# A change to a kernel

A Trainium2 kernel in raw Bass. Each change is traced through the code before it is run; then its result is given, and at the end why.

## The inputs

From the reference program:

~~~python
kernel_name = 'mk_conv_seq_d2_conv_nchw128_r2_345388'
~~~

The reference program's inputs, by name, type and shape:

~~~text
x: float32 [8, 64, 64, 64]
L0_conv_gn_g: float32 [64]
L0_conv_gn_b: float32 [64]
L0_conv_ciw: float32 [64, 64]
L0_conv_cib: float32 [64]
L0_conv_pe: float32 [1000, 64]
L0_conv_ln1g: float32 [64]
L0_conv_ln1b: float32 [64]
L0_conv_wq: float32 [64, 64]
L0_conv_bq: float32 [64]
L0_conv_wk: float32 [64, 64]
L0_conv_bk: float32 [64]
L0_conv_wv: float32 [64, 64]
L0_conv_bv: float32 [64]
L0_conv_win: float32 [192, 64]
L0_conv_bin_: float32 [192]
L0_conv_wout: float32 [64, 64]
L0_conv_bout: float32 [64]
L0_conv_ln2g: float32 [64]
L0_conv_ln2b: float32 [64]
L0_conv_w1: float32 [128, 64]
L0_conv_b1: float32 [128]
L0_conv_w2: float32 [128, 64]
L0_conv_b2: float32 [128]
L0_conv_w3: float32 [64, 128]
L0_conv_b3: float32 [64]
L0_conv_cow: float32 [64, 64]
L0_conv_cob: float32 [64]
L1_conv_w1: float32 [64, 64, 3, 3]
L1_conv_b1: float32 [64]
L1_conv_w2: float32 [64, 64, 3, 3]
L1_conv_b2: float32 [64]
~~~

## The kernel

This version passes the check below. Parts that the changes do not touch are left out, as marked.

~~~python
import concourse.bass as bass
from concourse import mybir
from contextlib import ExitStack
B, C, HW = 8, 64, 64
HEADS = 8
HD = C // HEADS
HID = 2 * C
PIX = HW * HW
TILE = 2 * HW
TILES = PIX // TILE
PAIRS = B // 2
P = 2 * C
SLOTS = HW // 2 + 1
PADW = HW + 2
STEPS = 3
H_STEP = 1.0 / 3.0
TAPS = 3
PRODS = 4
DUO = HW // 2
# ... lines 20 to 23 left out
def wait(eng, sem, n):
    if isinstance(n, int) and n <= 0:
        return
    eng.wait_ge(sem, n)
def setup_weights(nc, d, top):
    with ExitStack() as ctx:
        def sb(name, shape, dt=F32):
            return ctx.enter_context(nc.sbuf_tensor(name, shape, dt))
        def ps(name, shape):
            return ctx.enter_context(nc.psum_tensor(name, shape, F32))
        def sem(name):
            return ctx.enter_context(nc.semaphore(name))
# ... lines 36 to 49 left out
        cw2 = sb("cw2", [C, TAPS * TAPS, 2, C])
# ... lines 51 to 58 left out
        convf = sb("convf", [P, 2, TAPS, P])
        convu = sb("convu", [P, 2, PRODS, P])
        outer = sb("outer", [P, 2, P])
        xst = top["xs"][:, :, :, :].rearrange("p b s w -> p (b s w)")
# ... lines 63 to 75 left out
        core_loaded, rest_loaded, pe_done, dve_done = sem("core_loaded"), sem("rest_loaded"), sem("pe_done"), sem("dve_done")
        taps_loaded, cw2_done, taps_mm, convf_zero = sem("taps_loaded"), sem("cw2_done"), sem("taps_mm"), sem("convf_zero")
        convf_out, outer_done, sides_done, scaled = sem("convf_out"), sem("outer_done"), sem("sides_done"), sem("scaled")
        whi_done, wlo_done, wcat_act = sem("whi_done"), sem("wlo_done"), sem("wcat_act")
        xin = [sem(f"xin{p}") for p in range(PAIRS)]
        rs_ready, beta_moved = sem("rs_ready"), sem("beta_moved")
# ... lines 82 to 89 left out
        core = [
            (win[:, :, :], d["L0_conv_win"].rearrange("(t o) i -> o t i", t=3)),
            (top["consts"][:, :], d["consts"][:, 0:K_GRP]), (group[:, :], d["consts"][:, K_GRP:K_END]),
            (wout2[:, :, :], twice("L0_conv_wout")), (cow2[:, :, :], twice("L0_conv_cow")),
            (pen[:, :], d["L0_conv_pe"][0:B, :]),
            (wqkv[:, 0, :], d["L0_conv_wq"]), (wqkv[:, 1, :], d["L0_conv_wk"]), (wqkv[:, 2, :], d["L0_conv_wv"]),
# ... lines 96 to 101 left out
        rest = [(top["cols"][C * k:C * k + C, 0:1], column("L0_conv_ln2g")) for k in range(2)]
# ... lines 103 to 106 left out
        rest += [(top["cols"][:, col:col + 1], column(name)) for col, name in ((2, "L0_conv_b1"), (3, "L0_conv_b2"))]
        rest += [(top["cols"][C * k:C * k + C, col:col + 1], column(name)) for k in range(2) for col, name in
                 ((1, "L0_conv_bout"), (4, "L0_conv_cob"), (6, "L1_conv_b1"), (7, "L1_conv_b2"))]
        taps = [(cw[k][:, :, :], d[f"L1_conv_w{k + 1}"].rearrange("o i a b -> o i (a b)")) for k in range(2)]
        all_core, all_rest = 16 * len(core), 16 * len(rest)
        at = {}
        block = ctx.enter_context(nc.Block())
        def x_pair(p):
            return d["x"][2 * p:2 * p + 2].rearrange("b c h w -> (b c) (h w)")
        blocks = [(ky, a, b, slot) for ky in range(TAPS) for a in range(2) for b in range(2) for slot in range(2)
# ... lines 117 to 123 stand in the diff
                    .then_inc(cw2_done, 1)
            act.wait_ge(taps_mm, k + 1)
            act.wait_ge(convf_zero, k + 1)
            for ky, a, b, slot in blocks:
                ra, rb = slice(C * a, C * a + C), slice(C * b, C * b + C)
                act.activation(convf[ra, slot, :, rb], pt[3 + ky][ra, 0:TAPS * C].rearrange("p (t o) -> p t o", t=TAPS),
# ... lines 130 to 153 stand in the diff
            n = [0]
            def link(ins, name=None):
                n[0] += 1
                ins.then_inc(dve_done, 1)
                dve.wait_ge(dve_done, n[0])
                if name:
                    at[name] = n[0]
            def gn_chunks():
# ... lines 162 to 173 left out
            def low_weights(i):
                dve.wait_ge(wcat_act, i + 1)
                link(dve.scalar_tensor_tensor(top["wcat_lo"][0:C, i, :], wall[:, :], ga[:, i:i + 1],
                                              top["wcat_hi"][0:C, i, :].bitcast(F32), ALU.mult, ALU.subtract))
            link(dve.memset(ones1[:, :], 1.0))
            link(dve.memset(gexp[:, :], -0.5))
            link(dve.memset(top["half"][:, :], -0.5))
# ... lines 181 to 186 left out
            for k, col in enumerate((LN1B, BQ, BK, BV)):
# ... lines 188 to 191 left out
            for k in range(2):
                half = slice(C * k, C * k + C)
                link(dve.tensor_copy(top["woutT"][half, half], pt[1][half, 0:C]))
# ... lines 195 to 206 left out
            for k in range(2):
                cols = slice(C * (k + 1), C * (k + 2))
                link(dve.tensor_copy(basis[:, cols].rearrange("p (e h) -> p e h", h=HEADS),
# ... lines 210 to 218 left out
            link(dve.tensor_scalar(top["w1T"][:, :], w1raw[:, :], top["cols"][:, 0:1], None, ALU.mult))
# ... lines 220 to 222 left out
            link(dve.tensor_tensor(top["cols"][:, 4:5], pt[2][:, 0:1], top["cols"][:, 4:5], ALU.add))
            link(dve.tensor_tensor(top["cols"][:, 2:3], pt[2][:, 8:9], top["cols"][:, 2:3], ALU.add))
            link(dve.tensor_scalar(top["cols"][:, 8:9], top["cols"][:, 7:8], H_STEP, None, ALU.mult), "small")
# ... lines 226 to 253 left out
        def _(sp):
            for dst, src in core[0::2]:
                sp.dma_start(dst, src).then_inc(core_loaded, 16)
            for p in range(PAIRS):
                sp.dma_start(xst[:, PIX * p:PIX * (p + 1)], x_pair(p)).then_inc(xin[p], 16)
            sp.dma_start(top["xt"][:, :, :], d["x"].rearrange("b c h w -> c b (h w)")[:, :, 0:TILE])\
                .then_inc(top["xt_in"], 16)
            sp.wait_ge(dve_done, at["beta"])
            for part, weights in enumerate((top["wcat_hi"], top["wcat_lo"])):
                sp.dma_start(weights[C:C + 1, :, :].bitcast(F32), beta[:, part, :].bitcast(F32)).then_inc(beta_moved, 16)
            sp.wait_ge(beta_moved, 32)
        @block.scalar
        def _(act):
            for dst, src in core[1::2]:
                act.dma_start(dst, src).then_inc(core_loaded, 16)
            act.wait_ge(taps_loaded, 16 * len(taps))
            for k in range(2):
                conv_weights_act(act, k)
            act.wait_ge(dve_done, at["ga"])
            for i in range(B):
                act.activation(top["wcat_hi"][0:C, i, :], wall[:, :], ACT.Identity, scale=ga[:, i:i + 1])\
                    .then_inc(wcat_act, 1)
        @block.gpsimd
        def _(pool):
            for dst, src in taps:
                pool.dma_start(dst, src).then_inc(taps_loaded, 16)
            for dst, src in rest:
                pool.dma_start(dst, src).then_inc(rest_loaded, 16)
            for k in range(2):
                conv_weights_pool(pool, k)
            pool.wait_ge(dve_done, at["gvar"])
            pool.tensor_tensor(ga[:, :], gvar[:, :], gexp[:, :], ALU.pow).then_inc(rs_ready, 1)
        @block.tensor
        def _(pe):
            def need(name):
# ... lines 289 to 340 left out
def attention_block(nc, d, top):
    with ExitStack() as ctx:
        def sb(name, shape, dt=F32):
            return ctx.enter_context(nc.sbuf_tensor(name, shape, dt))
        def ps(name, shape):
            return ctx.enter_context(nc.psum_tensor(name, shape, F32))
        def sem(name):
            return ctx.enter_context(nc.semaphore(name))
        N = PAIRS * TILE
        S = B * B * HEADS
# ... lines 351 to 381 left out
        xhi_done, xlo_done, rows_zeroed = sem("xhi_done"), sem("xlo_done"), sem("rows_zeroed")
        xr_in = [sem("xr_in0"), sem("xr_in1")]
        qkv_mm, scoresT_mm, scores_mm, av_mm = sem("qkv_mm"), sem("scoresT_mm"), sem("scores_mm"), sem("av_mm")
        z1_mm, cen2_mm, g_mm, var2_mm = sem("z1_mm"), sem("cen2_mm"), sem("g_mm"), sem("var2_mm")
        rstd2_mm, a_mm, out_mm = sem("rstd2_mm"), sem("a_mm"), sem("out_mm")
        raw_out, scoresT_out, z_out, z1_out = sem("raw_out"), sem("scoresT_out"), sem("z_out"), sem("z1_out")
        sq2_out, cen2_out, exp_out, gelu_out = sem("sq2_out"), sem("cen2_out"), sem("exp_out"), sem("gelu_out")
        stats_done, tiny_done, smax_done, shift_done = sem("stats_done"), sem("tiny_done"), sem("smax_done"), sem("shift_done")
        den_done, rden_done, qkv_done, p1_dve = sem("den_done"), sem("rden_done"), sem("qkv_done"), sem("p1_dve")
        p2_dve, tn2_done, gated_done, x_done = sem("p2_dve"), sem("tn2_done"), sem("gated_done"), sem("x_done")
        var2_done = sem("var2_done")
        rstd1_done, rstd2_done, attn_done = sem("rstd1_done"), sem("rstd2_done"), sem("attn_done")
        p1_pool, p2_pool = sem("p1_pool"), sem("p2_pool")
        ident, center = top["consts"][:, K_ID:K_ID + P], top["consts"][:, K_CEN:K_CEN + P]
        cmean = top["consts"][:, K_MEAN:K_MEAN + P]
        cols = top["cols"]
# ... lines 398 to 400 left out
        xs = top["xs"]
        def upto(n):
            return min(n, TILES) if isinstance(n, int) else n
        def p1_product(eng, k, i, es=slice(0, HD)):
# ... lines 405 to 462 left out
        tkeep_out = sem("tkeep_out")
# ... lines 464 to 466 left out
        def pe_g(pe, t, k, e):
            if e == 1:
                wait(pe, shift_done, upto(t + 2))
            half = slice(C * e, C * e + C)
            pe.matmul((b6, b3)[e][:, :], top["w2T"][half, :], z1[k][half, :], start=True, stop=True).then_inc(g_mm, 1)
# ... lines 472 to 485 left out
        rrep_done = sem("rrep_done")
        def pe_a(pe, t, e):
# ... lines 488 to 492 left out
            half = slice(C * e, C * e + C)
            pe.matmul((b4, b6)[e][:, :], top["w1T"][half, :], tn2[half, :], start=True, stop=True).then_inc(a_mm, 1)
# ... lines 495 to 498 left out
        def pe_cow(pe, t, k, e):
            if isinstance(t, int):
                wait(pe, x_done, 4 * t)
            half = slice(C * e, C * e + C)
# ... lines 503 to 509 left out
        def act_xhi(act, t):
            act.wait_ge(xt_in, 16 * (t + 1))
            wait(act, qkv_mm, 4 * t)
            act.activation(top["xt_hi"][0:C, :, :], top["xt"][:, :, :], ACT.Identity).then_inc(xhi_done, 1)
        def pool_xlo(pool, t):
            pool.wait_ge(xhi_done, t + 1)
            wait(pool, xlo_done, 2 * t)
            for half in range(2):
                imgs = slice(half * B // 2, (half + 1) * B // 2)
                pool.tensor_tensor(top["xt_lo"][0:C, imgs, :], top["xt"][:, imgs, :],
                                   top["xt_hi"][0:C, imgs, :].bitcast(F32), ALU.subtract).then_inc(xlo_done, 1)
# ... lines 521 to 529 left out
        def act_scores_t(act, t):
            wait(act, scoresT_mm, t + 1)
            wait(act, scores_mm, t)
            act.activation(scoresT[:, :, :].rearrange("p a b -> p (a b)"), b2[:, :], ACT.Identity).then_inc(scoresT_out, 1)
        def act_keep(act, t, k):
            wait(act, raw_out, 4 * (t + 1))
            wait(act, z1_mm, t)
            act.activation(tkeep[:, :, :], traw[k][:, :, :], ACT.Identity).then_inc(tkeep_out, 1)
        def act_z(act, t):
            wait(act, av_mm, t + 1)
            wait(act, z1_mm, t)
            act.activation(z[:, :], b4[:, :], ACT.Identity).then_inc(z_out, 1)
        def act_z1(act, t, k):
            wait(act, z1_mm, t + 1)
            act.activation(z1[k][:, :], b6[:, :], ACT.Identity, bias=cols[:, 1:2]).then_inc(z1_out, 1)
        def act_center(act, t):
# ... lines 546 to 549 left out
            act.activation(cen2[:, :], b4[:, :], ACT.Identity).then_inc(cen2_out, 1)
        def act_exp(act, t):
# ... lines 552 to 554 left out
            act.activation(exps[:, :], shifted[:, :], ACT.Exp, scale=float(HD) ** -0.5).then_inc(exp_out, 1)
        def act_gelu(act, t, e):
            wait(act, g_mm, 2 * t + e + 1)
            wait(act, gated_done, 2 * t + e - 1)
            act.activation(gel[e][:, :], (b6, b3)[e][:, :], ACT.Gelu, bias=cols[:, 3:4]).then_inc(gelu_out, 1)
        def dve_softmax_max(dve, t):
            wait(dve, scores_mm, t + 1)
            wait(dve, rden_done, t)
            view = b3[:, :].rearrange("p (i j h) -> p i h j", i=B, j=B)
            dve.tensor_reduce(smax[:, :].rearrange("p (i h) -> p i h", i=B), view, AX.X, ALU.max).then_inc(smax_done, 1)
# ... lines 565 to 570 left out
        def dve_softmax_sum(dve, t):
            wait(dve, exp_out, t + 1)
            wait(dve, rden_done, t)
            dve.tensor_reduce(den[:, :].rearrange("p (i h) -> p i h", i=B),
                              exps[:, :].rearrange("p (i j h) -> p i h j", i=B, j=B), AX.X, ALU.add).then_inc(den_done, 1)
# ... lines 576 to 584 left out
        def dve_var1(dve, t, step):
            if step == 0:
                wait(dve, stats_done, B * (t + 1))
                wait(dve, rstd1_done, t)
                dve.tensor_tensor(tiny[:, 0, :], st1[:, :, 1], st1[:, :, 4], ALU.subtract).then_inc(tiny_done, 1)
                dve.tensor_tensor(tiny[:, 1, :], st1[:, :, 2], st1[:, :, 5], ALU.add).then_inc(tiny_done, 1)
            if step == 1:
# ... lines 592 to 594 left out
                dve.tensor_scalar(tiny[:, 1, :], tiny[:, 1, :], 1.0 / C, 1e-5, ALU.mult, ALU.add).then_inc(tiny_done, 1)
            if step == 2:
                wait(dve, tiny_done, 5 * t + 4)
                dve.tensor_tensor(tiny[:, 3, :], tiny[:, 2, :], tiny[:, 1, :], ALU.add).then_inc(tiny_done, 1)
        def dve_qkv(dve, t, k):
# ... lines 600 to 602 left out
            for i in range(B):
                dve.scalar_tensor_tensor(qkv[k][:, i, :], raw[k][:, i, :], rstd1[:, i:i + 1], top["brep"][:, :],
                                         ALU.mult, ALU.add).then_inc(qkv_done, 1)
        def dve_p1(dve, t, k, images):
# ... lines 607 to 610 left out
            p1_product(dve, k, ND, slice(0, HD // 2)).then_inc(p1_dve, 1)
# ... lines 612 to 621 left out
        def dve_var2(dve, t):
            wait(dve, var2_mm, t + 1)
            wait(dve, rstd2_done, t)
            dve.tensor_scalar(var2[:, :], b4[:, ::C], 1e-5, None, ALU.add).then_inc(var2_done, 1)
# ... lines 626 to 630 left out
        def dve_gated(dve, t, e):
# ... lines 632 to 634 left out
            dve.scalar_tensor_tensor(gated[e][:, :], (b4, b6)[e][:, :], cols[:, 2:3], gel[e][:, :], ALU.add, ALU.mult)\
                .then_inc(gated_done, 1)
        def dve_x(dve, t, k, e, rs=(0, 1)):
            if isinstance(t, int):
                dve.wait_ge(xr_in[k], 32 * ((t - k) // 2 + 1))
            else:
                dve.wait_ge(xr_in[k], (t - k) * 16 + 32)
            wait(dve, out_mm, 2 * t + e + 1)
# ... lines 643 to 649 stand in the diff
            wait(pool, tiny_done, 5 * t + 5)
            wait(pool, qkv_done, B * t)
            pool.tensor_tensor(rstd1[:, :], tiny[:, 3, :], top["half"][:, :], ALU.pow).then_inc(rstd1_done, 1)
        def pool_attn(pool, t):
            wait(pool, rden_done, t + 1)
            wait(pool, p2_dve, ND * t)
            wait(pool, p2_pool, NP * t)
            r = rden[:, :].rearrange("p (i h) -> p i h", i=B).unsqueeze(2).broadcast_to([P, B, B, HEADS])
# ... lines 658 to 664 left out
        def pool_rstd2(pool, t):
            wait(pool, var2_done, t + 1)
            wait(pool, rrep_done, t)
            pool.tensor_tensor(rstd2[:, :], var2[:, :], top["half"][:, :], ALU.pow).then_inc(rstd2_done, 1)
        def pool_p1(pool, t, k):
            wait(pool, qkv_done, B * (t + 1))
            wait(pool, scoresT_mm, t)
            for i in range(ND, B):
                p1_product(pool, k, i, slice(HD // 2 if i == ND else 0, HD)).then_inc(p1_pool, 1)
        def sp_xt(sp, t):
            wait(sp, xlo_done, 2 * t)
            src = x_flat[:, :, bass.ds(t * TILE, TILE)]
            sp.dma_start(top["xt"][:, :, :], src).then_inc(xt_in, 16)
        def sp_xr(sp, t, k):
            wait(sp, x_done, 4 * (t - 1))
            for r in range(2):
                half = slice(C * (1 - r), C * (1 - r) + C)
                sp.dma_start(xr[k][half, :, :],
                             x_rows[:, :, bass.ds(2 * t + r, 1), :].rearrange("c b r w -> c b (r w)")).then_inc(xr_in[k], 16)
        def pe_iteration(pe, t, k, new, mid, cur, old, last):
# ... lines 685 to 700 left out
            if cur:
# ... lines 702 to 705 left out
            if cur:
# ... lines 707 to 710 left out
            if cur:
# ... lines 712 to 715 left out
        def act_iteration(act, t, k, new, mid, cur, old, last):
# ... lines 717 to 736 left out
        def dve_iteration(dve, t, k, new, mid, cur, old, last):
# ... lines 738 to 741 left out
            if cur:
# ... lines 743 to 753 left out
            if last:
                dve_x(dve, t - 2, k, 0, (0,))
# ... lines 756 to 758 left out
            for step in range(3):
                if new:
                    dve_var1(dve, t + 2, step)
                if last:
                    dve_x(dve, t - 2, k, *((0, (1,)), (1, (0,)), (1, (1,)))[step])
# ... lines 764 to 768 left out
            if cur:
                dve_var2(dve, t)
        def pool_iteration(pool, t, k, new, mid, cur, old, last):
# ... lines 772 to 775 left out
            if cur:
# ... lines 777 to 783 left out
        def sp_iteration(sp, t, k, new, mid, cur, old, last):
            if not isinstance(t, int) or t + 4 < TILES:
                sp_xt(sp, t + 4)
            if cur:
                sp_xr(sp, t, k)
        def run(eng, iteration):
            def peeled(t):
                exists = [0 <= u < TILES for u in (t + 2, t + 1, t, t - 1, t - 2)]
                iteration(eng, t, t % 2, *exists)
            first, last = 4, TILES - 4
            for t in range(-2, first):
                peeled(t)
            with eng.Fori(first // 2, last // 2) as pair:
                for k in range(2):
                    iteration(eng, pair * 2 + k, k, True, True, True, True, True)
            for t in range(last, TILES + 2):
                peeled(t)
        block = ctx.enter_context(nc.Block())
        @block.tensor
        def _(pe):
            run(pe, pe_iteration)
        @block.scalar
        def _(act):
            act_xhi(act, 0)
            run(act, act_iteration)
        @block.vector
# ... lines 810 to 815 stand in the diff
            run(pool, pool_iteration)
        @block.sync
        def _(sp):
            sp_xt(sp, 1)
            run(sp, sp_iteration)
def conv_steps(nc, d, top):
    with ExitStack() as ctx:
        def sb(name, shape, dt=F32):
            return ctx.enter_context(nc.sbuf_tensor(name, shape, dt))
# ... lines 825 to 1075 stand in the diff
                sp_image(sp, img)
            sp.wait_ge(stored, STORED * B)
def program(nc, d):
    with ExitStack() as ctx:
        def sb(name, shape, dt=F32):
# ... lines 1081 to 1089 stand in the diff
            def sbi(name, shape, dt=F32):
                return inner.enter_context(nc.sbuf_tensor(name, shape, dt))
            top.update({
                "consts": sbi("consts", [P, K_GRP]),
                "half": sbi("half", [P, B]),
                "xt": sbi("xt", [C, B, TILE]),
                "xt_hi": sbi("xt_hi", [C + 1, B, TILE], F32R), "xt_lo": sbi("xt_lo", [C + 1, B, TILE], F32R),
                "wcat_hi": sbi("wcat_hi", [C + 1, B, 4 * C], F32R), "wcat_lo": sbi("wcat_lo", [C + 1, B, 4 * C], F32R),
                "woutT": sbi("woutT", [P, P]), "cowT": sbi("cowT", [P, C]),
# ... lines 1099 to 1104 left out
_INS = ["x"] + ["L0_conv_" + n for n in (
    "gn_g gn_b ciw cib pe ln1g ln1b wq bq wk bk wv bv win bin_ wout bout ln2g ln2b w1 b1 w2 b2 w3 b3 cow cob").split()] \
    + ["L1_conv_" + n for n in "w1 b1 w2 b2".split()]
def kernel(**inputs):
# ... lines 1109 to 1114 left out
    for k in range(2):
        half = slice(C * k, C * k + C)
        consts[half, K_CEN + C * k:K_CEN + C * k + C] = np.eye(C) - 1.0 / C
        consts[half, K_MEAN + C * k:K_MEAN + C * k + C] = 1.0 / C
# ... lines 1119 to 1128 left out
    d["out"] = nc.dram_tensor("out_y", (B, C, HW, HW), mb.dt.float32, kind="ExternalOutput").ap()
# ... lines 1130 to 1132 left out
~~~

## The check

Each version is built for the chip and then run in the instruction-level simulator with its race detector on. The run must end, and the outputs must be finite and agree with the reference within bounds. A version can fail by a data race, a semaphore race, a deadlock, NaN or inf, wrong values, a read of memory that it has not written, or a refusal by the build. The simulator fills memory that was never written with NaN and refuses most reads of bytes that still belong to an earlier tile.

## Change 1, to the kernel above

~~~diff
--- before.py
+++ after.py
@@ -117,7 +117,6 @@
                   if 2 * slot + a - b == ky]
         BLOCKS = len(blocks)
         def conv_weights_act(act, k):
-            h = (1.0, H_STEP)[k]
             wait(act, taps_mm, k)
             for half in range(2):
                 act.activation(cw2[:, :, half, :], cw[k][:, :, :].rearrange("o i t -> o t i"), ACT.Identity)\
@@ -130,24 +129,32 @@
                                ACT.Identity).then_inc(convf_out, 1)
             act.wait_ge(convf_out, BLOCKS * (k + 1))
             wait(act, wlo_done, k)
-            act.activation(convu[:, :, 0, :], convf[:, :, 0, :], ACT.Identity, scale=h).then_inc(scaled, 1)
-            act.activation(convu[:, :, 1, :], convf[:, :, 2, :], ACT.Identity, scale=-h).then_inc(scaled, 1)
-            act.wait_ge(sides_done, 2 * (k + 1))
-            act.activation(convu[:, :, 2:4, :], convu[:, :, 2:4, :], ACT.Identity, scale=0.5 * h).then_inc(scaled, 1)
-            act.wait_ge(scaled, 3 * (k + 1))
-            act.activation(top["cwh"][k][:, :, :, :], convu[:, :, :, :], ACT.Identity).then_inc(whi_done, 1)
+            if k == 0:
+                act.activation(convu[:, :, 0, :], convf[:, :, 0, :], ACT.Identity).then_inc(scaled, 1)
+                act.activation(convu[:, :, 1, :], convf[:, :, 2, :], ACT.Identity, scale=-1.0).then_inc(scaled, 1)
+                act.wait_ge(sides_done, 2)
+                act.activation(convu[:, :, 2:4, :], convu[:, :, 2:4, :], ACT.Identity, scale=0.5).then_inc(scaled, 1)
+                act.wait_ge(scaled, 3)
+                act.activation(top["cwh"][0][:, :, :, :], convu[:, :, :, :], ACT.Identity).then_inc(whi_done, 1)
+            else:
+                act.activation(convu[:, :, 0:TAPS, :], convf[:, :, :, :], ACT.Identity, scale=H_STEP).then_inc(scaled, 1)
+                act.wait_ge(scaled, 4)
+                act.activation(top["cwh"][1][:, :, :, :], convu[:, :, 0:TAPS, :], ACT.Identity).then_inc(whi_done, 1)
         def conv_weights_pool(pool, k):
             wait(pool, scaled, 3 * k)
             wait(pool, sides_done, 2 * k)
+            wait(pool, outer_done, k)
             wait(pool, wlo_done, k)
             pool.memset(convf[:, :, :, :], 0.0).then_inc(convf_zero, 1)
             pool.wait_ge(convf_out, BLOCKS * (k + 1))
-            pool.tensor_tensor(outer[:, :, :], convf[:, :, 0, :], convf[:, :, 2, :], ALU.add).then_inc(outer_done, 1)
-            pool.wait_ge(outer_done, k + 1)
-            for j, op in ((2, ALU.add), (3, ALU.subtract)):
-                pool.tensor_tensor(convu[:, :, j, :], outer[:, :, :], convf[:, :, 1, :], op).then_inc(sides_done, 1)
+            if k == 0:
+                pool.tensor_tensor(outer[:, :, :], convf[:, :, 0, :], convf[:, :, 2, :], ALU.add).then_inc(outer_done, 1)
+                pool.wait_ge(outer_done, 1)
+                for j, op in ((2, ALU.add), (3, ALU.subtract)):
+                    pool.tensor_tensor(convu[:, :, j, :], outer[:, :, :], convf[:, :, 1, :], op).then_inc(sides_done, 1)
             pool.wait_ge(whi_done, k + 1)
-            pool.tensor_tensor(top["cwl"][k][:, :, :, :], convu[:, :, :, :], top["cwh"][k][:, :, :, :].bitcast(F32),
+            taps = (PRODS, TAPS)[k]
+            pool.tensor_tensor(top["cwl"][k][:, :, :, :], convu[:, :, 0:taps, :], top["cwh"][k][:, :, :, :].bitcast(F32),
                                ALU.subtract).then_inc(wlo_done, 1)
         @block.vector
         def _(dve):
@@ -643,7 +650,7 @@
             for r in rs:
                 half = slice(C * (1 - r), C * (1 - r) + C)
                 dve.scalar_tensor_tensor(
-                    xs[half, e::2, bass.ds(t + r, 1), :].rearrange("p q s w -> p q (s w)"),
+                    xs[half, e::2, bass.ds(t + r, 1), 1:1 + HW].rearrange("p q s w -> p q (s w)"),
                     out_of(e, r).rearrange("p (q w) -> p q w", q=PAIRS), cols[half, 4:5], xr[k][half, e::2, :],
                     ALU.add, ALU.add).then_inc(x_done, 1)
         def pool_rstd1(pool, t):
@@ -810,6 +817,7 @@
         def _(dve):
             dve.memset(xs[0:C, :, 0, :], 0.0).then_inc(rows_zeroed, 1)
             dve.memset(xs[C:P, :, SLOTS - 1, :], 0.0).then_inc(rows_zeroed, 1)
+            dve.memset(xs[:, :, :, 0:PADW:PADW - 1], 0.0).then_inc(rows_zeroed, 1)
             run(dve, dve_iteration)
         @block.gpsimd
         def _(pool):
@@ -825,251 +833,213 @@
         def sem(name):
             return ctx.enter_context(nc.semaphore(name))
         QA = [(0, 7), (7, 7), (14, 7), (21, 6), (27, 6)]
-        QM = [(8 * q, 8) for q in range(4)]
-        NA, NM = len(QA), len(QM)
-        PER_STEP = NA + NM
-        PER_IMAGE = STEPS * PER_STEP
-        MOST = 8
-        RING = 3
-        tiles = [(s, c, q) for s in range(STEPS) for c in range(2) for q in range((NM, NA)[c])]
+        NA = len(QA)
+        WIDE, CHUNK = 16, 8
+        NW, NC = 2, 4
+        PER_IMAGE = STEPS * NA
+        RING, BANKS = 3, 4
         xs, cols = top["xs"], top["cols"]
         a_hi, a_lo = (sb(n, [P, SLOTS, PRODS, DUO], F32R) for n in ("a_hi", "a_lo"))
-        m_hi, m_lo = (sb(n, [P, SLOTS + 1, PRODS, DUO], F32R) for n in ("m_hi", "m_lo"))
-        m1b = [sb(f"m1b{k}", [P, MOST, DUO]) for k in range(RING)]
-        duo = [sb(f"duo{k}", [P, 2, MOST, DUO]) for k in range(RING)]
-        hidden = [sb(f"hidden{k}", [P, MOST, PADW]) for k in range(RING)]
-        mixed = [sb(f"mixed{k}", [P, MOST, PRODS, DUO]) for k in range(RING)]
-        cur = sb("cur", [P, SLOTS, PADW])
-        banks = [[ctx.enter_context(nc.psum_tensor(f"conv{k}_{h}", [P, 2, MOST, DUO], F32)) for h in range(2)]
-                 for k in range(4)]
-        zeroed, conv_mm, m1_out, sums_done, duo_done = sem("zeroed"), sem("conv_mm"), sem("m1_out"), sem("sums_done"), sem("duo_done")
-        relu_done, x_added, mix03_done, mix12_done = sem("relu_done"), sem("x_added"), sem("mix03_done"), sem("mix12_done")
-        hi03_done, hi12_done, lo03_done, lo12_done = sem("hi03_done"), sem("hi12_done"), sem("lo03_done"), sem("lo12_done")
+        h_hi, h_lo = (sb(n, [P, SLOTS + 1, PADW], F32R) for n in ("h_hi", "h_lo"))
+        m1b = [sb(f"m1b{k}", [P, WIDE, DUO]) for k in range(NW)]
+        y = [sb(f"y{k}", [P, WIDE, HW]) for k in range(NW)]
+        mixed = [sb(f"mixed{k}", [P, 7, PRODS, DUO]) for k in range(RING)]
+        wino = ctx.enter_context(nc.psum_tensor("wino", [P, PRODS, WIDE, DUO], F32))
+        flat = [ctx.enter_context(nc.psum_tensor(f"flat{k}", [P, CHUNK, HW], F32)) for k in range(BANKS)]
+        zeroed, m1_mm, m2_mm, m03_mm, flat_mm = sem("zeroed"), sem("m1_mm"), sem("m2_mm"), sem("m03_mm"), sem("flat_mm")
+        m1_out, sums_done, y_done, x_added = sem("m1_out"), sem("sums_done"), sem("y_done"), sem("x_added")
+        h_hi_done, h_lo_done, mix_done = sem("h_hi_done"), sem("h_lo_done"), sem("mix_done")
+        a_hi_done, a_lo_done = sem("a_hi_done"), sem("a_lo_done")
         result_done, stored = sem("result_done"), sem("stored")
-        fetched, staged = sem("fetched"), sem("staged")
-        ZEROED = 1 + 4 + RING
-        def slot_tile(slots, last):
-            return [q for q, (s0, cnt) in enumerate(slots) if s0 <= last < s0 + cnt][0]
-        def bank_free(n):
-            before = [k for k in range(n) if k % 4 == n % 4]
-            return before[-1] + 1 if before else [k for k in range(PER_IMAGE) if k % 4 == n % 4][-1] + 1 - PER_IMAGE
+        ZEROED = 4
+        def steps(img, s):
+            return img * STEPS + s
         def pairs(view):
             return view.rearrange("p s (j two) -> p two s j", two=2)
-        def stored_tile(img, s0, cnt):
-            return xs[:, bass.ds(img, 1), s0:s0 + cnt, :].rearrange("p b s w -> p (b s) w")
-        def fetch(act, q, x):
+        def image(img):
+            return xs[:, bass.ds(img, 1), :, :].rearrange("p b s w -> p (b s) w")
+        def mixes(last, s):
+            return not (last and s == STEPS - 1)
+        def product(pe, q, j):
+            k = 0
+            for slot in range(2):
+                for w, x in ((top["cwh"][0], a_hi), (top["cwh"][0], a_lo), (top["cwl"][0], a_hi)):
+                    m = pe.matmul(wino[:, j, :, :], w[:, slot, j, :],
+                                  x[:, WIDE * q + slot:WIDE * q + slot + WIDE, j, :], start=(k == 0), stop=(k == 5))
+                    k += 1
+            return m
+        def pe_wino(pe, img, s, q):
+            g = steps(img, s)
+            n = g * NW + q
+            pe.wait_ge(a_lo_done, g * NA + (3, 5)[q])
+            wait(pe, m1_out, n)
+            product(pe, q, 2).then_inc(m1_mm, 1)
+            wait(pe, sums_done, n * 2)
+            product(pe, q, 3).then_inc(m2_mm, 1)
+            wait(pe, y_done, n)
+            product(pe, q, 0)
+            product(pe, q, 1).then_inc(m03_mm, 1)
+        def freed(img, k):
+            if k >= BANKS:
+                return img * PER_IMAGE + k - BANKS + 1
+            return img * PER_IMAGE - PER_IMAGE + [j for j in range(PER_IMAGE) if j % BANKS == k][-1] + 1
+        def pe_flat(pe, img, s, q):
             s0, cnt = QA[q]
-            act.activation(cur[:, s0:s0 + cnt, 1:1 + HW], x, ACT.Identity).then_inc(fetched, 1)
-        def target(n):
-            s, c, q = tiles[n]
-            s0, cnt = (QM, QA)[c][q]
-            hi, lo = ((m_hi, m_lo), (a_hi, a_lo))[c]
-            s0 += 1 - c
-            return hi[:, s0:s0 + cnt, :, :], lo[:, s0:s0 + cnt, :, :], cnt
-        def mixes(last, n):
-            return not (last and n >= PER_IMAGE - NA)
-        def mix03(eng, src, cnt, v, r):
-            if not (isinstance(v, int) and v < RING):
-                eng.wait_ge(lo03_done, v - RING + 1)
-            eng.tensor_tensor(mixed[r][:, 0:cnt, 0:2, :].rearrange("p s two j -> p two s j"),
-                              pairs(src[:, :, 0:HW]), pairs(src[:, :, 2:2 + HW]), ALU.subtract).then_inc(mix03_done, 1)
-        def mix12(eng, src, cnt, v, r):
-            if not (isinstance(v, int) and v < RING):
-                eng.wait_ge(lo12_done, v - RING + 1)
-            even = src[:, :, 1:1 + HW].rearrange("p s (j two) -> p s j two", two=2)[:, :, :, 0]
-            odd = src[:, :, 1:1 + HW].rearrange("p s (j two) -> p s j two", two=2)[:, :, :, 1]
-            eng.tensor_tensor(mixed[r][:, 0:cnt, 2, :], even, odd, ALU.add).then_inc(mix12_done, 1)
-            eng.tensor_tensor(mixed[r][:, 0:cnt, 3, :], odd, even, ALU.subtract).then_inc(mix12_done, 1)
-        def act_hi03(act, exists, n, v, r):
-            if exists:
-                hi, lo, cnt = target(n)
-                act.wait_ge(mix03_done, v + 1)
-                act.activation(hi[:, :, 0:2, :], mixed[r][:, 0:cnt, 0:2, :], ACT.Identity).then_inc(hi03_done, 1)
-        def act_hi12(act, exists, n, v, r):
-            if exists:
-                hi, lo, cnt = target(n)
-                act.wait_ge(mix12_done, 2 * v + 2)
-                act.activation(hi[:, :, 2:4, :], mixed[r][:, 0:cnt, 2:4, :], ACT.Identity).then_inc(hi12_done, 1)
-        def dve_lo(dve, n, v, r):
-            hi, lo, cnt = target(n)
-            dve.wait_ge(hi03_done, v + 1)
-            dve.tensor_tensor(lo[:, :, 0:2, :], mixed[r][:, 0:cnt, 0:2, :], hi[:, :, 0:2, :].bitcast(F32),
-                              ALU.subtract).then_inc(lo03_done, 1)
-        def pool_lo(pool, n, v, r):
-            hi, lo, cnt = target(n)
-            pool.wait_ge(hi12_done, v + 1)
-            pool.tensor_tensor(lo[:, :, 2:4, :], mixed[r][:, 0:cnt, 2:4, :], hi[:, :, 2:4, :].bitcast(F32),
-                               ALU.subtract).then_inc(lo12_done, 1)
-        def pe_image(pe, img, first):
-            base = img * PER_IMAGE
-            for n, (s, c, q) in enumerate(tiles):
-                need = bank_free(n)
-                if not (first and need <= 0):
-                    pe.wait_ge(duo_done, base + need)
-                s0, cnt = (QM, QA)[c][q]
-                if c == 0:
-                    v = s * PER_STEP + slot_tile(QA, s0 + cnt)
-                else:
-                    v = s * PER_STEP + NA + slot_tile(QM, min(s0 + cnt - 1, SLOTS - 2))
-                pe.wait_ge(lo03_done, base + v + 1)
-                pe.wait_ge(lo12_done, base + v + 1)
-                hi, lo = ((a_hi, a_lo), (m_hi, m_lo))[c]
-                wh, wl = top["cwh"][c], top["cwl"][c]
-                for j in range(PRODS):
-                    k = 0
-                    for slot in range(2):
-                        for w, x in ((wh, hi), (wh, lo), (wl, hi)):
-                            m = pe.matmul(banks[n % 4][j // 2][:, j % 2, 0:cnt, :], w[:, slot, j, :],
-                                          x[:, s0 + slot:s0 + slot + cnt, j, :], start=(k == 0), stop=(k == 5))
-                            k += 1
-                m.then_inc(conv_mm, 1)
-        def act_m1(act, img, n, first):
-            s, c, q = tiles[n]
-            cnt = (QM, QA)[c][q][1]
-            act.wait_ge(conv_mm, img * PER_IMAGE + n + 1)
-            if not (first and n < RING):
-                act.wait_ge(sums_done, 2 * (img * PER_IMAGE + n - RING + 1))
-            act.activation(m1b[n % RING][:, 0:cnt, :], banks[n % 4][1][:, 0, 0:cnt, :], ACT.Identity,
-                           bias=cols[:, (6, 8)[c]:(7, 9)[c]]).then_inc(m1_out, 1)
-        def act_result(act, img, n, last):
-            s, c, q = tiles[n]
+            k = s * NA + q
+            pe.wait_ge(h_lo_done, steps(img, s) * NC + min(s0 + cnt - 1, SLOTS - 2) // CHUNK + 1)
+            wait(pe, x_added, freed(img, k))
+            i = 0
+            for w, x in ((top["cwh"][1], h_hi), (top["cwh"][1], h_lo), (top["cwl"][1], h_hi)):
+                for slot in range(2):
+                    for kx in range(TAPS):
+                        m = pe.matmul(flat[k % BANKS][:, 0:cnt, :], w[:, slot, kx, :],
+                                      x[:, s0 + slot:s0 + slot + cnt, kx:kx + HW], start=(i == 0), stop=(i == 17))
+                        i += 1
+            m.then_inc(flat_mm, 1)
+        def pe_image(pe, img):
+            for s in range(STEPS):
+                for q in range(NW):
+                    pe_wino(pe, img, s, q)
+                for q in range(NA):
+                    pe_flat(pe, img, s, q)
+        def act_m1(act, img, s, q):
+            n = steps(img, s) * NW + q
+            act.wait_ge(m1_mm, n + 1)
+            wait(act, sums_done, (n - NW + 1) * 2)
+            act.activation(m1b[q][:, :, :], wino[:, 2, :, :], ACT.Identity, bias=cols[:, 6:7]).then_inc(m1_out, 1)
+        def act_hidden(act, img, s, q):
+            act.wait_ge(y_done, steps(img, s) * NW + q + 1)
+            for c in range(2):
+                s0 = WIDE * q + CHUNK * c
+                act.activation(h_hi[:, 1 + s0:1 + s0 + CHUNK, 1:1 + HW], y[q][:, CHUNK * c:CHUNK * (c + 1), :], ACT.Relu)\
+                    .then_inc(h_hi_done, 1)
+        def act_a_hi(act, v, q):
             s0, cnt = QA[q]
-            act.wait_ge(x_added, img * (XA * STEPS) + XA * s + adds(q + 1))
-            act.activation(stored_tile(img, s0, cnt), cur[:, s0:s0 + cnt, 1:1 + HW], ACT.Relu).then_inc(result_done, 1)
-            if not last:
-                act.wait_ge(staged, img * NA + q + 1)
-                act.wait_ge(result_done, img * NA + q + 1)
-                fetch(act, q, hidden[n % RING][:, 0:cnt, 1:1 + HW])
-        def act_image(act, img, first, last):
-            base = img * PER_IMAGE
-            for n, (s, c, q) in enumerate(tiles):
-                s0, cnt = (QM, QA)[c][q]
-                act_m1(act, img, n, first)
-                if c == 1 and s == STEPS - 1 and not last:
-                    act.activation(hidden[n % RING][:, 0:cnt, 1:1 + HW], stored_tile(img + 1, s0, cnt), ACT.Identity)\
-                        .then_inc(staged, 1)
-                act_hi12(act, mixes(last, n - 2), n - 2, base + n - 2 + NA, (n - 2 + NA) % RING)
-                act_hi03(act, mixes(last, n - 1), n - 1, base + n - 1 + NA, (n - 1 + NA) % RING)
-                if c == 0:
-                    act.wait_ge(duo_done, base + n + 1)
-                    act.activation(pairs(hidden[n % RING][:, 0:cnt, 1:1 + HW]), duo[n % RING][:, :, 0:cnt, :], ACT.Relu)\
-                        .then_inc(relu_done, 1)
-                elif s == STEPS - 1:
-                    if q > 0:
-                        act_result(act, img, n - 1, last)
-                    if q == NA - 1:
-                        act_result(act, img, n, last)
-        XA = NA + 2
-        def adds(q):
-            return q + (q >= 1) + (q == NA)
-        def dve_image(dve, img, first, last):
-            base = img * PER_IMAGE
-            for n, (s, c, q) in enumerate(tiles):
-                s0, cnt = (QM, QA)[c][q]
-                y = duo[n % RING]
-                dve.wait_ge(m1_out, base + n + 1)
-                for half, op in ((0, ALU.add), (1, ALU.subtract)):
-                    dve.tensor_tensor(y[:, half, 0:cnt, :], m1b[n % RING][:, 0:cnt, :], banks[n % 4][1][:, 1, 0:cnt, :],
-                                      op).then_inc(sums_done, 1)
-                dve.wait_ge(sums_done, 2 * (base + n + 1))
-                dve.tensor_tensor(y[:, :, 0:cnt, :], y[:, :, 0:cnt, :], banks[n % 4][0][:, :, 0:cnt, :], ALU.add)\
-                    .then_inc(duo_done, 1)
-                if mixes(last, n - 1):
-                    dve_lo(dve, n - 1, base + n - 1 + NA, (n - 1 + NA) % RING)
-                if c == 1:
-                    dve.wait_ge(duo_done, base + n + 1)
-                    if s == 0:
-                        dve.wait_ge(fetched, img * NA + q + 1)
-                    parts = [(slice(0, P), s0, cnt)]
-                    if q == 0:
-                        parts = [(slice(C, P), 0, 1), (slice(0, P), 1, cnt - 1)]
-                    if q == NA - 1:
-                        parts = [(slice(0, P), s0, cnt - 1), (slice(0, C), SLOTS - 1, 1)]
-                    for part, p0, pc in parts:
-                        xv = pairs(cur[part, p0:p0 + pc, 1:1 + HW])
-                        dve.tensor_tensor(xv, xv, y[part, :, p0 - s0:p0 - s0 + pc, :], ALU.add).then_inc(x_added, 1)
-                if mixes(last, n):
-                    mix03(dve, source(dve, img, n), cnt, base + n + NA, (n + NA) % RING)
-        def source(eng, img, n):
-            s, c, q = tiles[n]
-            s0, cnt = (QM, QA)[c][q]
-            if c == 0:
-                eng.wait_ge(relu_done, img * (NM * STEPS) + NM * s + q + 1)
-                return hidden[n % RING][:, 0:cnt, :]
-            if s < STEPS - 1:
-                eng.wait_ge(x_added, img * (XA * STEPS) + XA * s + adds(q + 1))
-            else:
-                eng.wait_ge(staged, img * NA + q + 1)
-                return hidden[n % RING][:, 0:cnt, :]
-            return cur[:, s0:s0 + cnt, :]
-        def pool_image(pool, img, first, last):
-            base = img * PER_IMAGE
-            for n, (s, c, q) in enumerate(tiles):
-                if mixes(last, n - 2):
-                    pool_lo(pool, n - 2, base + n - 2 + NA, (n - 2 + NA) % RING)
-                if mixes(last, n):
-                    cnt = (QM, QA)[c][q][1]
-                    mix12(pool, source(pool, img, n), cnt, base + n + NA, (n + NA) % RING)
-        def first_mix(eng, mix, split, lag):
-            for q, (s0, cnt) in enumerate(QA):
-                eng.wait_ge(fetched, q + 1)
-                mix(eng, cur[:, s0:s0 + cnt, :], cnt, q, q % RING)
-                if q < NA - lag:
-                    split(eng, PER_IMAGE - NA + q, q, q % RING)
+            act.wait_ge(mix_done, v + 1)
+            act.activation(a_hi[:, s0:s0 + cnt, :, :], mixed[q % RING][:, 0:cnt, :, :], ACT.Identity).then_inc(a_hi_done, 1)
+        def act_result(act, img, q):
+            s0, cnt = QA[q]
+            act.wait_ge(x_added, img * PER_IMAGE + (STEPS - 1) * NA + q + 1)
+            view = image(img)[:, s0:s0 + cnt, 1:1 + HW]
+            act.activation(view, view, ACT.Relu).then_inc(result_done, 1)
+        def act_image(act, img, last):
+            for s in range(STEPS):
+                for q in range(NW):
+                    act_m1(act, img, s, q)
+                    act_hidden(act, img, s, q)
+                if mixes(last, s):
+                    act.wait_ge(m03_mm, (steps(img, s) + 1) * NW)
+                for q in range(NA):
+                    if mixes(last, s):
+                        act_a_hi(act, (steps(img, s) + 1) * NA + q, q)
+                    if s == STEPS - 1:
+                        act_result(act, img, q)
+        def dve_y(dve, img, s, q):
+            n = steps(img, s) * NW + q
+            dve.wait_ge(m1_out, n + 1)
+            dve.wait_ge(m2_mm, n + 1)
+            wait(dve, h_hi_done, (n - NW + 1) * 2)
+            even_odd = pairs(y[q][:, :, :])
+            for half, op in ((0, ALU.add), (1, ALU.subtract)):
+                dve.tensor_tensor(even_odd[:, half], m1b[q][:, :, :], wino[:, 3, :, :], op).then_inc(sums_done, 1)
+            dve.wait_ge(m03_mm, n + 1)
+            dve.wait_ge(sums_done, (n + 1) * 2)
+            dve.tensor_tensor(even_odd, even_odd, wino[:, 0:2, :, :], ALU.add).then_inc(y_done, 1)
+        def dve_h_lo(dve, img, s, q):
+            for c in range(2):
+                s0 = WIDE * q + CHUNK * c
+                dve.wait_ge(h_hi_done, steps(img, s) * NC + q * 2 + c + 1)
+                dve.scalar_tensor_tensor(h_lo[:, 1 + s0:1 + s0 + CHUNK, 1:1 + HW], y[q][:, CHUNK * c:CHUNK * (c + 1), :], 0.0,
+                                         h_hi[:, 1 + s0:1 + s0 + CHUNK, 1:1 + HW].bitcast(F32), ALU.max, ALU.subtract)\
+                    .then_inc(h_lo_done, 1)
+        def dve_x(dve, img, s, q):
+            s0, cnt = QA[q]
+            k = s * NA + q
+            dve.wait_ge(flat_mm, img * PER_IMAGE + k + 1)
+            parts = [(slice(0, P), s0, cnt)]
+            if q == 0:
+                parts = [(slice(C, P), 0, 1), (slice(0, P), 1, cnt - 1)]
+            if q == NA - 1:
+                parts = [(slice(0, C), SLOTS - 1, 1), (slice(0, P), s0, cnt - 1)]
+            for part, p0, pc in parts:
+                view = xs[part, bass.ds(img, 1), p0:p0 + pc, 1:1 + HW].rearrange("p b s w -> p (b s) w")
+                m = dve.scalar_tensor_tensor(view, flat[k % BANKS][part, p0 - s0:p0 - s0 + pc, :], cols[part, 8:9], view,
+                                             ALU.add, ALU.add)
+            m.then_inc(x_added, 1)
+        def dve_mix(dve, src, q):
+            s0, cnt = QA[q]
+            r = mixed[q % RING]
+            x = src[:, s0:s0 + cnt, :]
+            dve.tensor_tensor(r[:, 0:cnt, 0:2, :].rearrange("p s two j -> p two s j"),
+                              pairs(x[:, :, 0:HW]), pairs(x[:, :, 2:2 + HW]), ALU.subtract)
+            even_odd = pairs(x[:, :, 1:1 + HW])
+            dve.tensor_tensor(r[:, 0:cnt, 2, :], even_odd[:, 0], even_odd[:, 1], ALU.add)
+            dve.tensor_tensor(r[:, 0:cnt, 3, :], even_odd[:, 1], even_odd[:, 0], ALU.subtract).then_inc(mix_done, 1)
+        def dve_a_lo(dve, v, q):
+            s0, cnt = QA[q]
+            dve.wait_ge(a_hi_done, v + 1)
+            dve.tensor_tensor(a_lo[:, s0:s0 + cnt, :, :], mixed[q % RING][:, 0:cnt, :, :],
+                              a_hi[:, s0:s0 + cnt, :, :].bitcast(F32), ALU.subtract).then_inc(a_lo_done, 1)
+        def dve_image(dve, img, last):
+            for s in range(STEPS):
+                for q in range(NW):
+                    dve_y(dve, img, s, q)
+                    dve_h_lo(dve, img, s, q)
+                v = (steps(img, s) + 1) * NA
+                for q in range(NA):
+                    dve_x(dve, img, s, q)
+                    if mixes(last, s):
+                        if s < STEPS - 1:
+                            dve.wait_ge(x_added, img * PER_IMAGE + s * NA + q + 1)
+                            dve_mix(dve, image(img), q)
+                        else:
+                            dve_mix(dve, image(img + 1), q)
+                        if q > 0:
+                            dve_a_lo(dve, v + q - 1, q - 1)
+                if mixes(last, s):
+                    dve_a_lo(dve, v + NA - 1, NA - 1)
         out = d["out"].rearrange("b c (p r) w -> b r c p w", r=2)
-        STORED = 16 * 2 * NM
+        STORED = 16 * 2 * NC
         def sp_image(sp, img):
-            for q in range(NM):
-                s0 = 8 * q
-                sp.wait_ge(result_done, img * NA + slot_tile(QA, s0 + 8) + 1)
-                sp.dma_start(out[bass.ds(img, 1), 0, :, s0:s0 + 8, :].rearrange("b c p w -> (b c) p w"),
-                             xs[C:P, bass.ds(img, 1), s0:s0 + 8, :].rearrange("c b p w -> c (b p) w")).then_inc(stored, 16)
-                sp.dma_start(out[bass.ds(img, 1), 1, :, s0:s0 + 8, :].rearrange("b c p w -> (b c) p w"),
-                             xs[0:C, bass.ds(img, 1), s0 + 1:s0 + 9, :].rearrange("c b p w -> c (b p) w")).then_inc(stored, 16)
+            for q in range(NC):
+                s0 = CHUNK * q
+                need = [k for k, (a, cnt) in enumerate(QA) if a <= s0 + CHUNK < a + cnt][0] + 1
+                sp.wait_ge(result_done, img * NA + need)
+                sp.dma_start(out[bass.ds(img, 1), 0, :, s0:s0 + CHUNK, :].rearrange("b c p w -> (b c) p w"),
+                             image(img)[C:P, s0:s0 + CHUNK, 1:1 + HW]).then_inc(stored, 16)
+                sp.dma_start(out[bass.ds(img, 1), 1, :, s0:s0 + CHUNK, :].rearrange("b c p w -> (b c) p w"),
+                             image(img)[0:C, s0 + 1:s0 + 1 + CHUNK, 1:1 + HW]).then_inc(stored, 16)
         block = ctx.enter_context(nc.Block())
         @block.tensor
         def _(pe):
             pe.wait_ge(zeroed, ZEROED)
-            pe_image(pe, 0, True)
+            pe_image(pe, 0)
             with pe.Fori(1, B) as img:
-                pe_image(pe, img, False)
+                pe_image(pe, img)
         @block.scalar
         def _(act):
             act.wait_ge(zeroed, ZEROED)
-            for q in range(2):
-                fetch(act, q, stored_tile(0, *QA[q]))
-            for q in range(NA - 1):
-                if q + 2 < NA:
-                    fetch(act, q + 2, stored_tile(0, *QA[q + 2]))
-                act_hi03(act, True, PER_IMAGE - NA + q, q, q % RING)
-                if q < NA - 2:
-                    act_hi12(act, True, PER_IMAGE - NA + q, q, q % RING)
-            act_image(act, 0, True, False)
+            for q in range(NA):
+                act_a_hi(act, q, q)
+            act_image(act, 0, False)
             with act.Fori(1, B - 1) as img:
-                act_image(act, img, False, False)
-            act_image(act, B - 1, False, True)
+                act_image(act, img, False)
+            act_image(act, B - 1, True)
         @block.vector
         def _(dve):
-            dve.memset(cur[:, :, 0:PADW:PADW - 1], 0.0).then_inc(zeroed, 1)
-            for t in (m_hi, m_lo):
-                dve.memset(t[:, 0, :, :].bitcast(F32), 0.0).then_inc(zeroed, 1)
-                dve.memset(t[:, SLOTS, :, :].bitcast(F32), 0.0).then_inc(zeroed, 1)
-            for t in hidden:
-                dve.memset(t[:, :, 0:PADW:PADW - 1], 0.0).then_inc(zeroed, 1)
+            for t in (h_hi, h_lo):
+                dve.memset(t[:, :, 0:PADW:PADW - 1].bitcast(F32), 0.0).then_inc(zeroed, 1)
+                dve.memset(t[:, 0:SLOTS + 1:SLOTS, :].bitcast(F32), 0.0).then_inc(zeroed, 1)
             dve.wait_ge(zeroed, ZEROED)
-            first_mix(dve, mix03, dve_lo, 1)
-            dve_image(dve, 0, True, False)
+            for q in range(NA):
+                dve_mix(dve, image(0), q)
+                if q > 0:
+                    dve_a_lo(dve, q - 1, q - 1)
+            dve_a_lo(dve, NA - 1, NA - 1)
+            dve_image(dve, 0, False)
             with dve.Fori(1, B - 1) as img:
-                dve_image(dve, img, False, False)
-            dve_image(dve, B - 1, False, True)
-        @block.gpsimd
-        def _(pool):
-            pool.wait_ge(zeroed, ZEROED)
-            first_mix(pool, mix12, pool_lo, 2)
-            pool_image(pool, 0, True, False)
-            with pool.Fori(1, B - 1) as img:
-                pool_image(pool, img, False, False)
-            pool_image(pool, B - 1, False, True)
+                dve_image(dve, img, False)
+            dve_image(dve, B - 1, True)
         @block.sync
         def _(sp):
             with sp.Fori(0, B) as img:
@@ -1081,9 +1051,9 @@
             return ctx.enter_context(nc.sbuf_tensor(name, shape, dt))
         top = {
             "cols": sb("cols", [P, 9]),
-            "cwh": [sb(f"cwh{k}", [P, 2, PRODS, P], F32R) for k in range(2)],
-            "cwl": [sb(f"cwl{k}", [P, 2, PRODS, P], F32R) for k in range(2)],
-            "xs": sb("xs", [P, B, SLOTS, HW]),
+            "cwh": [sb(f"cwh{k}", [P, 2, (PRODS, TAPS)[k], P], F32R) for k in range(2)],
+            "cwl": [sb(f"cwl{k}", [P, 2, (PRODS, TAPS)[k], P], F32R) for k in range(2)],
+            "xs": sb("xs", [P, B, SLOTS, PADW]),
         }
         top["xt_in"] = ctx.enter_context(nc.semaphore("xt_in"))
         with ExitStack() as inner:
~~~

### Trace

1. Hunks in order.
- `conv_weights_act`/`conv_weights_pool`: k=0 keeps four Winograd products unscaled. k=1 writes three scaled plain taps. Touched: `convf`, `convu`, `outer`, `scaled`, `sides_done`, `outer_done`, `whi_done`, `wlo_done`.
- Attention `dve_x`: writes columns 1..64 of the padded `xs`.
- Attention DVE block: a third memset, for the pad columns.
- `conv_steps`: rewritten. Conv 1 is Winograd in PSUM `wino`, conv 2 is direct in `flat`. The GpSimd block is removed, with new semaphores, `h_hi`/`h_lo`, `y`, and `mixed` with four products.
- `program`: `cwh[1]`/`cwl[1]` hold three taps, and `xs` has rows of 66.

2. Weight preparation. For k=0 `scaled` reaches 3 and `sides_done` 2. For k=1 the GpSimd memset of `convf` waits for scaled 3, sides 2, outer 1 and wlo 1, all reached by k=0. ACT waits `wlo_done` 1 before overwriting `convu`, then raises `scaled` to 4 and waits for 4. GpSimd subtracts after `whi_done` 2, over `convu[:, :, 0:3, :]`, whose shape matches `[P,2,3,P]`. Nothing in k=1 waits for more sides. The factor H_STEP sits in the second weights and in `cols[:, 8:9]`; the first conv has factor 1. The algebra holds.

3. Padded `xs`. Setup staging needs 4*4096 = 16384 words and 8*33*66 = 17424 exist. Staged x would pollute the pads, but `dve.memset(xs[:, :, :, 0:PADW:PADW - 1], 0.0)` clears them after setup. Does the later `dve_x` touch the pads? Its slice is `1:1 + HW`, so no. Its `(s w)` merge has s of size 1; the passing `stored_tile` likewise merges a size-one dim whose stride does not fit its neighbour, so that form is known to build.

4. The third memset rewrites the corners of the two row memsets, on the same engine, with no wait between them. Is it a hazard? All three write zero, and the VectorE queue is strict FIFO. The Trainium skill (VectorE: DVE Perf Modes) warns about a same-engine read after a write; this is write after write with equal values. A strict detector might still object, so it stays a residual doubt. The same overlap exists at the `h_hi`/`h_lo` corners, where `dve.wait_ge(zeroed, ZEROED)` collects 4 increments, two per tensor.

5. PSUM. `wino[:, j]` is 16*32*4 = 2048 bytes, one bank each, four banks. Each `flat` is 8*64*4 = 2048 bytes, four banks. The total is 8. Matmul widths are 512 and at most 448. Every group starts and stops in its own bank.

6. Conv 1 waits, first trip g=0: `a_lo_done` 3 for q=0 reads rows 0..16, and row 16 lies in (14,7), the third tile. q=1 waits 5 for rows 16..32. On a middle trip g=4 the wait for q=0 is 23, that is 20 plus 3. PE rewrites bank 2 after `m1_out` n, bank 3 after `sums_done` 2n, and banks 0 and 1 after `y_done` n. These are exactly the last readers. ACT reads bank 2 while PE fills bank 3, so the banks differ. DVE reads bank 3 after `m2_mm` and banks 0 and 1 after `m03_mm`.

7. Reuse of `m1b` and `y`. `m1b[q]` was last used at n-2. The wait `(n - NW + 1) * 2` = 2(n-1) covers its two sums. `y[q]` waits `h_hi_done` 2(n-1), covering both ACT reads of n-2. Its DVE reader `h_lo` of n-2 is closed through `h_lo_done`, the flat matmuls, the next `m1_mm` and then `m1_out`. The in-place add waits `sums_done` (n+1)*2.

8. Hidden rows. `h_hi` rows 1..32 hold data; rows 0 and 33 are zero. Flat q=0 reads rows 0..7 and needs hidden slot 6, chunk count 1. q=1 needs slot 13, count 2; q=2 slot 20, count 3; q=3 slot 26, count 4; q=4 is clamped to 31, count 4. Does the next step overwrite rows still being read? ACT waits `y_done`, which follows `m03_mm`, issued on PE after all earlier flat matmuls; the Trainium skill (TensorE: Matmul & The Clock Gate) says matmuls start and complete in program order. `h_lo` follows `h_hi_done`. Closed.

9. Flat banks. k=4 waits `x_added` 1, k=14 waits 11. At img=1, k=0 waits 13 (user j=12), k=1 waits 14, k=2 waits 15, k=3 waits 12 (j=11). All match. At img=0 the negative integers skip.

10. `dve_x` for q=0 and q=4 issues two instructions and increments only on the second. PE frees the bank, and ACT's result reads both, on that count. Similarly `dve_mix` increments only on its third instruction. Does a later VectorE completion cover the earlier ones? The Trainium skill (PSUM — Partial Sum Buffer) calls this queue strict FIFO, and the next op starts only after the pipe flush. A following DVE read waits the semaphore too. Accepted, with a doubt about the detector's strictness.

11. `mixed` reuse. `dve_mix` q=3 writes buffer 0, which ACT read for q=0; `dve_a_lo(0)` waited `a_hi_done` and was issued before. The old explicit `lo03_done` wait is gone, but reader and writer are both on DVE in queue order with other ops between. For q=3 the intervening issues are a_lo(1), x(2), mix(2) and more. It closes for FIFO hardware.

12. `a_hi` overwrite. ACT waits `m03_mm` (g+1)*2, after every conv 1 read. `a_lo` follows `a_hi_done`. For the next image, mixing reads `image(img + 1)`, still untouched by its updates. On the last image the final step skips mixes, and `act_a_hi` skips likewise. `mix_done` numbering: 5 from the prologue, then 5 per step; v = 5 at g=0 waits 6. Correct.

13. Progress. PE flat k=4 needs `x_added` 1, and DVE adds tile 0 after `flat_mm` 1. DVE a_lo(0) comes after mix(1), and ACT a_hi(0) needs mix(0) and `m03_mm` 2, already met. At s=2 `act_result(q)` follows a_hi(q) and needs x(q), which precedes mix(q). No cycle. Stores: 8 DMAs per image give STORED = 128. Tile needs: row 8 is in tile 1, so 2; row 16 gives 3; 24 gives 4; 32 gives 5.

14. Operands. `dve_x` has one PSUM input and one SBUF input starting at the same partition. The `wino[:, 0:2]` read matches the shape of `even_odd`. `h_hi` slices `kx:kx + HW` are element aligned. Conv SBUF: xs 69696, weights 14336, a 33792, h 17952, m1b 4096, y 8192, mixed 10752, about 159 KB, which fits. In attention the net growth is 2112-2048 = 64 bytes; that total cannot be formed from printed lines.

15. Weighing. Counts, banks, halos and scaling all agree. The riskiest access is ACT's read of `mixed` after only the third DVE instruction increments `mix_done`; `act.wait_ge(mix_done, v + 1)` closes it given in-order VectorE completion. The overlapping corner memsets and the unwaited `mixed` rewrite would fail as a data race only under a detector that distrusts same-queue order. The forecast is a pass, with a data race as the main alternative.

Verdict before the run: it passes the check (chance of passing: 64 in 100).

### Result

The version failed with a data race.

~~~text
RaceCondition: Single-core race (core 0)
WRITE(xs) without proper synchronization with prior op WRITE(xs) which is DVE instruction #91, but this WRITE is only synchronized with DVE instructions through #90.
Prior Instruction I-2512 : DVE Memset out=[dt.float32@xs_set:[[17424, 64], [2178, 8], [1, 66]]] mode=Const constant=0  update:S[rows_zeroed]++1
Current Instruction I-2514 : DVE Memset out=[dt.float32@xs_set:[[17424, 128], [66, 264], [65, 2]]] mode=Const constant=0  update:S[rows_zeroed]++1
~~~

## Trying a fix

Step 4 names it: I-2514, the pad `dve.memset`, rewrites corners of I-2512, DVE #91, while synchronized only through #90. `rows_zeroed` must be waited for first. Its `h_hi`/`h_lo` corners need `zeroed` likewise, and step 11's `mixed` rewrite needs `a_lo_done`.

~~~diff
--- before.py
+++ after.py
@@ -818,4 +818,5 @@
             dve.memset(xs[0:C, :, 0, :], 0.0).then_inc(rows_zeroed, 1)
             dve.memset(xs[C:P, :, SLOTS - 1, :], 0.0).then_inc(rows_zeroed, 1)
+            dve.wait_ge(rows_zeroed, 2)
             dve.memset(xs[:, :, :, 0:PADW:PADW - 1], 0.0).then_inc(rows_zeroed, 1)
             run(dve, dve_iteration)
@@ -967,6 +968,7 @@
                                              ALU.add, ALU.add)
             m.then_inc(x_added, 1)
-        def dve_mix(dve, src, q):
+        def dve_mix(dve, src, v, q):
             s0, cnt = QA[q]
+            wait(dve, a_lo_done, v - 1)
             r = mixed[q % RING]
             x = src[:, s0:s0 + cnt, :]
@@ -992,7 +994,7 @@
                         if s < STEPS - 1:
                             dve.wait_ge(x_added, img * PER_IMAGE + s * NA + q + 1)
-                            dve_mix(dve, image(img), q)
+                            dve_mix(dve, image(img), v + q, q)
                         else:
-                            dve_mix(dve, image(img + 1), q)
+                            dve_mix(dve, image(img + 1), v + q, q)
                         if q > 0:
                             dve_a_lo(dve, v + q - 1, q - 1)
@@ -1028,10 +1030,11 @@
         @block.vector
         def _(dve):
-            for t in (h_hi, h_lo):
+            for k, t in enumerate((h_hi, h_lo)):
                 dve.memset(t[:, :, 0:PADW:PADW - 1].bitcast(F32), 0.0).then_inc(zeroed, 1)
+                dve.wait_ge(zeroed, 2 * k + 1)
                 dve.memset(t[:, 0:SLOTS + 1:SLOTS, :].bitcast(F32), 0.0).then_inc(zeroed, 1)
             dve.wait_ge(zeroed, ZEROED)
             for q in range(NA):
-                dve_mix(dve, image(0), q)
+                dve_mix(dve, image(0), q, q)
                 if q > 0:
                     dve_a_lo(dve, q - 1, q - 1)
~~~

Each overlapping memset now follows a wait for the earlier one. Before mix `v`, splits through `v - 2` have been issued, so `a_lo_done` can reach `v - 1`; that covers every earlier user of the buffer, including `q` 3 and 4 of the previous step. The waits add no cycle. The main remaining risk is the single increment after several VectorE instructions; the message's "through #90" suggests that it covers the earlier ones. A pass is likelier than not. Chance of passing: 77 in 100.

The patched version passed the check.

The pass confirms that the reported order was the fault. The patch cures it by real waits and keeps the whole change; the simulator's pass is no run on a chip. For `q` 3 and 4, `v - 1` counts one split more than the buffer's last user needs, and for `q` 2 after the prologue three more. The `zeroed` and `a_lo_done` hunks were not run alone, so neither is proven necessary. The printed code shows no other place to mend.

## Why change 1 failed

The deciding rule comes from the message: VectorE's issue order does not order two writes to the same bytes for this checker; a wait on the earlier write's increment does. The message speaks of VectorE: the accumulating matmuls of one group write the same PSUM bytes with no wait between them, and the patched version passes.

Before the change, `xs` had rows of `HW` and no pad memset. Its two row memsets lay on different partitions, so neither rewrote the other's bytes.

For the named pair only the checker objects: the code shows both memsets write 0.0, so either order leaves the same bytes.

The trace in hindsight. Step 4 found the exact overlap, then set it aside as "a residual doubt" on the ground "All three write zero, and the VectorE queue is strict FIFO". The printed code has no wait between the memsets, while passing VectorE code waits on its own increments, as in `dve.wait_ge(sums_done, 2 * (base + n + 1))`. For the `h_hi`/`h_lo` corners it cited `dve.wait_ge(zeroed, ZEROED)`, which follows all four memsets and orders none of them against another.

Step 11 closed the `mixed` reuse on the same ground. In the prologue, mix(3) rewrites buffer 0 after a_lo(0) read it, and the failing version has no VectorE wait covering that read: waiting for a_hi(1) reaches back only to mix(1). The kernel before the change had `eng.wait_ge(lo03_done, v - RING + 1)` there, and the patched version waits `a_lo_done` for `v - 1`. That read-then-write pair likely would be flagged (not run).

Step 10's ground that "the next op starts only after the pipe flush" is too strong: a VectorE instruction that is not held starts earlier. The check still accepted the single increments after several VectorE instructions.

Step 15 listed both unwaited overlaps, yet ranked them below a pass.

To carry over. When a change adds a border memset or drops a wait on a reused buffer, intersect the access with earlier ones on the same engine. This checker requires a completion wait, directly or through another engine, or an explicit drain between two overlapping VectorE writes, even of the same constant. That it asks the same for a read followed by a write is inferred from the `lo03_done` wait that the change dropped; no run tested it alone.
